# A change to a kernel

A Trainium2 kernel in raw Bass. Each change is traced through the code before it is run; then its result is given, and at the end why.

## The inputs

The reference program's inputs, by name, type and shape:

~~~text
L0_attn_x: float32 [2, 1024, 128]
L0_attn_Wq: float32 [512, 128]
L0_attn_Wk: float32 [512, 128]
L0_attn_Wv: float32 [1024, 128]
L0_attn_Wa: float32 [1024, 128]
L0_attn_ba: float32 [1024]
L0_attn_Wb: float32 [8, 128]
L0_attn_bb: float32 [8]
L0_attn_Wg: float32 [1024, 128]
L0_attn_Wo: float32 [128, 1024]
L0_attn_qc_w: float32 [512, 1, 4]
L0_attn_qc_b: float32 [512]
L0_attn_kc_w: float32 [512, 1, 4]
L0_attn_kc_b: float32 [512]
L0_attn_vc_w: float32 [1024, 1, 4]
L0_attn_vc_b: float32 [1024]
L0_attn_ln_w: float32 [128]
L0_attn_ln_b: float32 [128]
L0_ffn_router_w: float32 [8, 128]
L0_ffn_w1: float32 [128, 1536]
L0_ffn_w2: float32 [1536, 128]
L1_attn_w_kv_down: float32 [128, 128]
L1_attn_w_kv_up: float32 [128, 2048]
L1_attn_w_q: float32 [128, 1024]
L1_attn_w_out: float32 [1024, 128]
L1_ffn_W_router: float32 [128, 8]
L1_ffn_b_router: float32 [8]
L1_ffn_W1: float32 [8, 128, 512]
L1_ffn_b1: float32 [8, 512]
L1_ffn_W2: float32 [8, 512, 128]
L1_ffn_b2: float32 [8, 128]
~~~

## The kernel

This version passes the check below. Parts that the changes do not touch are left out, as marked.

~~~python
from contextlib import ExitStack
import concourse.bass as bass
from concourse import mybir
F32 = mybir.dt.float32
BF16 = mybir.dt.bfloat16
ALU = mybir.AluOpType
ACT = mybir.ActivationFunctionType
AX = mybir.AxisListType
P = 128
B, T, C = 2, 1024, 128
NT = B * T // P
H, DK, DV, TAPS = 8, 64, 128, 4
G = H * DK // P
TS = 64
NS = T // TS
CH = 16
NC = TS // CH
BK = 4
NB = CH // BK
# ... lines 20 to 25 left out
        self.order = list(dict.fromkeys(name.split(".")[0] for name in self.names))
# ... lines 27 to 31 left out
        return vector, sum((item in self.by_vector) == vector for item in filled)
class Chain:
    def __init__(self, engine, semaphore):
        self.engine, self.semaphore, self.count = engine, semaphore, 0
# ... lines 36 to 39 left out
def stage_end(nc, sems):
    numbers = sorted(s.num for s in sems)
    first = [n for n in numbers if n - 1 not in numbers]
    last = [n for n in numbers if n + 1 not in numbers]
    for lo, hi in zip(first, last):
        nc.gpsimd.sem_clear(range(lo, hi + 1))
    nc.all_engine_barrier()
# ... lines 47 to 90 left out
def delta_attention(nc, cst, ps, d, res):
    with ExitStack() as ctx:
        def sb(name, shape, dt=F32):
            return ctx.enter_context(nc.sbuf_tensor(name, shape, dt))
        def sem(name):
            return ctx.enter_context(nc.semaphore(name))
        HB = H * B
        NBLK = TS // BK
        N = B * TS
        HALF = 4 * N
# ... lines 101 to 137 left out
                def _(pool):
                    nc.gpsimd.memset(xT[:, :, 0:PAD], 0.0)
                    nc.gpsimd.memset(xT[:, :, PAD + T:], 0.0)
                    nc.gpsimd.memset(res[:, 0, :], 0.0)
                    make_constants(nc, pool, cst_made, cst)
# ... lines 143 to 168 left out
        last = sb("last", [P, 2, H, DK])
# ... lines 170 to 180 left out
        yT = sb("yT", [C, N])
# ... lines 182 to 189 left out
        every = list(S.values()) + [dve_chain, pool_chain]
# ... lines 191 to 381 left out
        def pool_prepare(pool, ring, f, nx, part, ends_before=0):
# ... lines 383 to 469 left out
        def act_k_rows(act, cc, b, pairs, base=B):
# ... lines 471 to 479 left out
        def act_decays(act, cc, b, base=B):
# ... lines 481 to 484 left out
            nc.scalar.copy(decay[:, B * (cc % 2) + b, :, :], ps[:, 4, :].rearrange("p (g v) -> p g v", g=G)).then_inc(
                S["f_kept"], 1)
        def dve_masks(dve, cc, b, base=B):
# ... lines 488 to 493 left out
            mm.then_inc(S["g_kept"], 1)
            nc.vector.tensor_tensor(qkm[:, B * (cc % 2) + b, :], ps[:, 5, QK_AT:QK_AT + P], cst["causal_head"][:, :],
                                    ALU.mult).then_inc(S["q_kept"], 1)
        GM_AT = [0, 96, 160]
# ... lines 498 to 500 left out
            def _(pe):
                for item in only_pre.names:
                    pe_item(pe, only_pre, 0, 0, item, 0, 0)
                pe.wait_ge(S["copied"], 16)
                for b in range(B):
                    pe_products(pe, 0, b, 0)
                    pe_decays(pe, 0, b, 0)
            @block.scalar
            def _(act):
                for item in only_pre.order:
                    act_item(act, only_pre, 0, 0, item)
                for b in range(B):
                    act_k_rows(act, 0, b, range(G), 0)
                    act_decays(act, 0, b, 0)
            @block.gpsimd
            def _(pool):
                nc.gpsimd.memset(o[:, 1, :, :, :], 0.0)
                pool_prepare(pool, only_pre, 0, 0, "near")
                pool.wait_ge(S["d_done"], 1)
                pool_ends(pool, 0, 0)
                pool.wait_ge(S["last_done"], B)
                pool_prepare(pool, only_pre, 0, 0, 0)
                pool_prepare(pool, only_pre, 0, 0, 1)
            @block.vector
            def _(dve):
                ch = Chain(dve, dve_chain)
                for slot in range(17):
                    dve_slot(dve, ch, only_pre, 0, 0, slot, 0)
                    if slot == 7:
                        scan(ch, nc.vector.tensor_tensor, 0, 0)
                for b in range(B):
                    dve_masks(dve, 0, b, 0)
        stage_end(nc, every)
        with nc.Fori(0, NS // 2) as it:
# ... lines 535 to 537 left out
            with nc.Block() as block:
                @block.tensor
                def _(pe):
# ... lines 541 to 546 left out
                    def start(cc, b):
# ... lines 548 to 556 left out
                        for g in range(G):
                            for half in halves_of_v:
                                mm = pe.matmul(zo[half, :, g, :], lhsT=state[:, b, g, half],
                                               rhs=kq[:, f, b, c, :, :, g, :, :].rearrange("p q i h s -> p (q i) (h s)"),
                                               start=False, stop=(g == G - 1), skip_group_check=True)
                        mm.then_inc(z_ready[b], 1)
                    def turn(cc, b, i):
                        pe.wait_ge(w_ready[b], NB * cc + i + 1)
                        if i < NB - 1:
                            pe.transpose(ps[0:BK * H, 2 + b, 0:P], w[:, b, i, :, :].rearrange("p h s -> p (h s)"),
                                         cst["ident"][:, :]).then_inc(wt_ready[b], 1)
                        else:
                            pe.transpose(ps[:, 2 + b, P:2 * P], w[:, b, :, :, :].rearrange("p i h s -> p (i h s)"),
                                         cst["ident"][:, :]).then_inc(wt_ready[b], 1)
                    def take_off(cc, b, i):
# ... lines 572 to 575 left out
                        lo = BK * H * (i + 1)
                        for half in halves_of_v:
                            mm = pe.matmul(ps[half, b, lo:P], lhsT=wtb[:, b, half], rhs=gm[:, n % 4, i, lo:P], start=False,
                                           stop=True, skip_group_check=True)
                        mm.then_inc(z_ready[b], 1)
                    def finish(cc, b):
# ... lines 582 to 589 left out
                        for g in range(G):
                            mm = pe.matmul(ps[:, 4, g * P:(g + 1) * P], lhsT=kfull[:, n % 4, g, :], rhs=wtf[:, b, :],
                                           start=True, stop=True, skip_group_check=True)
                        mm.then_inc(p_ready[b], 1)
# ... lines 594 to 596 left out
                        pe.matmul(ps[:, b, P:2 * P], lhsT=wtf[:, b, :], rhs=qkm[:, n % 4, :], start=False, stop=True,
                                  skip_group_check=True).then_inc(o_ready[b], 1)
# ... lines 599 to 650 left out
                def _(act):
                    def keep(cc, b, i):
                        act.wait_ge(wt_ready[b], NB * cc + i + 1)
                        if i < NB - 1:
                            nc.scalar.copy(wtb[:, b, :], ps[0:BK * H, 2 + b, 0:P]).then_inc(wt_kept[b], 1)
                        else:
                            if cc >= 1:
                                act.wait_ge(o_ready[b], cc)
                            nc.scalar.copy(wtf[:, b, :], ps[:, 2 + b, P:2 * P]).then_inc(wt_kept[b], 1)
# ... lines 660 to 740 left out
            def _(pe):
                for item in only_post.names:
                    pe_item(pe, only_post, 0, 1, item, 0, NS - 1)
            @block.scalar
            def _(act):
                for item in only_post.order:
                    act_item(act, only_post, 0, 1, item)
            @block.gpsimd
            def _(pool):
                ch = Chain(pool, pool_chain)
                pool_rstd(pool, ch, only_post, 0)
                pool_gate(pool, ch, only_post, 0)
            @block.vector
            def _(dve):
                ch = Chain(dve, dve_chain)
                for slot in range(16):
                    dve_slot(dve, ch, only_post, 0, 1, slot, NS - 1)
def layer_norm(nc, ctx, cst, ps, res, xT, name, loads=(), arrived=(), out=None):
    GT = 4
    groups = range(NT // GT)
    with ExitStack() as own:
        def sb(n, shape, dt=F32):
            return own.enter_context(nc.sbuf_tensor(f"{name}_{n}", shape, dt))
        total, mean, var, std = (sb(n, [P, NT]) for n in ("total", "mean", "var", "std"))
        sq = sb("sq", [P, NT, C])
        centred, squared, summed, rooted, done, turned, stored, chain = (
            ctx.enter_context(nc.semaphore(f"{name}_{n}")) for n in
# ... lines 768 to 771 left out
        with nc.Block() as block:
            @block.sync
            def _(sp):
                for semaphore, pairs in loads:
                    for dst, src in pairs:
                        sp.dma_start(dst, src).then_inc(semaphore, 16)
                for semaphore, transfers in arrived:
                    sp.wait_ge(semaphore, 16 * transfers)
                if out is not None:
                    for g in groups:
                        sp.wait_ge(done, g + 1)
                        sp.dma_start(of(out, g), of(res, g)).then_inc(stored, 16)
                    sp.wait_ge(stored, 16 * len(groups))
            @block.vector
            def _(dve):
# ... lines 787 to 792 left out
                for g in groups:
                    dve.wait_ge(squared, g + 1)
                    nc.vector.tensor_reduce(of(var, g), of(sq, g), axis=AX.X, op=ALU.add).then_inc(summed, 1)
# ... lines 796 to 801 left out
            def _(act):
# ... lines 803 to 805 left out
                for g in groups:
                    act.wait_ge(summed, g + 1)
                    nc.scalar.activation(of(std, g), of(var, g), ACT.Sqrt, bias=cst["eps"][:, 0:1], scale=1.0 / C).then_inc(
                        rooted, 1)
                if xT is not None:
                    for g in groups:
                        act.wait_ge(turned, g + 1)
                        nc.scalar.copy(xT[:, g * GT * P:(g + 1) * GT * P], ps[:, g, :])
            @block.tensor
            def _(pe):
                if xT is not None:
                    for g in groups:
                        pe.wait_ge(done, g + 1)
                        for t in range(GT):
                            mm = pe.transpose(ps[:, g, t * P:(t + 1) * P], res[:, GT * g + t, :], cst["ident"][:, :])
                        mm.then_inc(turned, 1)
NE = 8
TOP = 2
def route(nc, ctx, cst, ps, xT, wr, bias, comb, name):
    with ExitStack() as own:
        def sb(n, shape):
            return own.enter_context(nc.sbuf_tensor(f"{name}_{n}", shape, F32))
        score, shifted, part = sb("score", [P, NT, NE]), sb("shifted", [P, NT, NE]), sb("part", [P, NT, NE])
        above, equal = sb("above", [P, NT, NE, NE]), sb("equal", [P, NT, NE, NE])
        rank, total = sb("rank", [P, NT, NE]), sb("total", [P, NT])
        logits, scored, shift_done, exp_done, chain = (ctx.enter_context(nc.semaphore(f"{name}_{n}")) for n in
# ... lines 832 to 834 left out
        with nc.Block() as block:
            @block.tensor
            def _(pe):
                for n in range(NT):
                    mm = pe.matmul(out[:, n, :], lhsT=xT[:, n * P:(n + 1) * P], rhs=wr[:, :], start=True, stop=True,
                                   skip_group_check=True)
                mm.then_inc(logits, 1)
            @block.scalar
            def _(act):
                if bias is None:
                    act.wait_ge(logits, 1)
                    nc.scalar.activation(score[:, :, :], out, ACT.Sigmoid).then_inc(scored, 1)
                else:
                    act.wait_ge(shift_done, 1)
                    nc.scalar.activation(part[:, :, :], shifted[:, :, :], ACT.Exp).then_inc(exp_done, 1)
            @block.vector
            def _(dve):
# ... lines 852 to 863 left out
                mine = score[:, :, :].unsqueeze(3).to_broadcast(square)
# ... lines 865 to 871 left out
                if bias is not None:
                    dve.wait_ge(exp_done, 1)
# ... lines 874 to 880 left out
def experts(nc, ctx, cst, ps, xT, res, comb, w1, w2, widths, b1, b2, name):
    tiles = [w // P for w in widths]
    first = [sum(tiles[:e]) for e in range(NE + 1)]
    most = max(tiles)
    QT = 4
    PASSES = 2
    with ExitStack() as own:
        def sb(n, shape):
            return own.enter_context(nc.sbuf_tensor(f"{name}_{n}", shape, F32))
# ... lines 890 to 894 left out
        sems = {n: ctx.enter_context(nc.semaphore(f"{name}_{n}")) for n in
                "up rect_a rect_v relu_done kept_v down added start turned turned_kept bias_done chain".split()}
        total = first[NE]
        squared = b1 is None
        with nc.Fori(0, NT // QT // PASSES) as it:
            def part(s):
# ... lines 901 to 906 left out
            with nc.Block() as block:
                @block.tensor
                def _(pe):
# ... lines 910 to 918 left out
                    def down(E):
# ... lines 920 to 927 left out
                        for t in range(QT):
                            for j in range(tiles[e]):
                                mm = pe.matmul(ps[:, 4 + e % 2, t * P:(t + 1) * P], lhsT=hT[:, e % 2, j, t * P:(t + 1) * P],
                                               rhs=w2[:, first[e] + j, :], start=(j == 0), stop=(j == tiles[e] - 1),
                                               skip_group_check=True)
                        mm.then_inc(sems["down"], 1)
                    def bias(s):
                        pe.wait_ge(sems["start"], 1)
                        for t in range(QT):
                            mm = pe.transpose(ps[0:NE, 6, t * P:(t + 1) * P], now[:, s, t, :], cst["ident"][:, :])
                        mm.then_inc(sems["turned"], 1)
                        pe.wait_ge(sems["turned_kept"], s + 1)
                        for t in range(QT):
                            mm = pe.matmul(ps[:, 7, t * P:(t + 1) * P], lhsT=nowT[:, t, :], rhs=b2[:, :], start=True, stop=True,
                                           skip_group_check=True)
                        mm.then_inc(sems["bias_done"], 1)
# ... lines 944 to 955 left out
                def _(act):
                    for E in range(PASSES * NE):
                        e = E % NE
                        if e == 0 and not squared:
                            act.wait_ge(sems["turned"], E // NE + 1)
                            nc.scalar.copy(nowT[:, :, :], ps[0:NE, 6, :].rearrange("p (t e) -> p t e", t=QT)).then_inc(
                                sems["turned_kept"], 1)
                        for m, M in hidden(E):
# ... lines 964 to 968 left out
                            elif m % 2 == 0:
# ... lines 970 to 972 left out
                                nc.scalar.activation(place(e, m), ps[:, m % 4, :], ACT.Relu, bias=b1[:, m:m + 1]).then_inc(
                                    sems["rect_a"], 1)
                @block.vector
                def _(dve):
# ... lines 977 to 992 left out
                    def begin(s):
                        mine = res[:, bass.ts(part(s), QT), :]
                        if squared:
                            ch.step(nc.vector.tensor_copy(acc[:, :, :], mine))
                        else:
                            dve.wait_ge(sems["bias_done"], s + 1)
                            ch.step(nc.vector.tensor_tensor(acc[:, :, :], mine, ps[:, 7, :].rearrange("p (t c) -> p t c", t=QT),
                                                            ALU.add))
                    nc.vector.tensor_copy(now[:, :, :, :], comb[:, bass.ts(it, PASSES * QT), :].rearrange(
# ... lines 1002 to 1005 left out
                    for E in range(PASSES * NE):
# ... lines 1007 to 1011 left out
                            dve.wait_ge(sems["added"], QT * E)
                        for t in range(QT):
                            nc.vector.scalar_tensor_tensor(out=acc[:, t, :], in0=ps[:, 4 + e % 2, t * P:(t + 1) * P],
                                                           scalar=now[:, s, t, e:e + 1], in1=acc[:, t, :], op0=ALU.mult,
                                                           op1=ALU.add).then_inc(sems["added"], 1)
                        if e == NE - 1:
                            dve.wait_ge(sems["added"], QT * (E + 1))
                            ch.step(nc.vector.tensor_copy(res[:, bass.ts(part(s), QT), :], acc[:, :, :]))
                            if s + 1 < PASSES:
                                begin(s + 1)
            stage_end(nc, list(sems.values()))
# ... lines 1023 to 1277 stand in the diff
        @block.sync
        def _(sp):
            for semaphore, pairs in loads:
                for dst, src in pairs:
                    sp.dma_start(dst, src).then_inc(semaphore, 16)
        @block.tensor
# ... lines 1284 to 1291 stand in the diff
        def _(dve):
            for m in range(NT // 4):
                dve.wait_ge(out_done, m + 1)
                part = res[:, 4 * m:4 * m + 4, :]
                nc.vector.tensor_tensor(part, part, ps[:, m, :].rearrange("p (t c) -> p t c", t=4), ALU.add)
F0_WIDTHS = [128] * 4 + [256] * 4
F1_WIDTHS = [512] * NE
def program(nc, d, out):
    with ExitStack() as ctx:
        def sb(name, shape, dt=F32):
            return ctx.enter_context(nc.sbuf_tensor(name, shape, dt))
        ps = ctx.enter_context(nc.psum_tensor("ps", [P, 8, 512], F32))
        cst = {"ident": sb("ident", [P, P]), "centre": sb("centre", [P, P]), "mean_col": sb("mean_col", [P, 1]), "minus_half": sb("minus_half", [P, H]),
               "head_sum": sb("head_sum", [P, 2, P]), "same_head": sb("same_head", [P, P]), "eps": sb("eps", [P, 1]),
               "pair_rows": sb("pair_rows", [P, G]), "lower": sb("lower", [P, NE, NE]),
               "causal_head": sb("causal_head", [P, P]), "above_diag": sb("above_diag", [P, P], BF16),
               "ident16": sb("ident16", [P, P], BF16)}
        stream = sb("stream", [P, 1 + NT, C])
        res = stream[:, 1:, :]
        delta_attention(nc, cst, ps, d, stream)
        xT = sb("xTn", [C, B * T])
# ... lines 1313 to 1319 stand in the diff
            ff = sum(F0_WIDTHS)
            w1, w2, wr = (own.enter_context(nc.sbuf_tensor(n, shape, F32)) for n, shape in
# ... lines 1322 to 1328 stand in the diff
        layer_norm(nc, ctx, cst, ps, res, xT, "n1", arrived=[(attention_loaded, 4)])
        yT = sb("b_yT", [P, NP, B * T])
        softmax_attention(nc, ctx, cst, ps, (wdown, wq, wkv), xT, yT)
        ff = sum(F1_WIDTHS)
        w1, w2, wr = sb("f1_w1", [C, ff]), sb("f1_w2", [P, ff // P, C]), sb("f1_wr", [C, NE])
        b1, b2, br = sb("f1_b1", [P, ff // P]), sb("f1_b2", [NE, C]), sb("f1_br", [P, NE])
        f1_pairs = [(wr[:, :], d["f1_wr"]), (br[:, :], d["f1_br"].partition_broadcast(P)),
                    (w1[:, :].rearrange("c (e f) -> c e f", e=NE), d["f1_w1"]), (w2[:, :, :], d["f1_w2"]),
                    (b1[:, :], d["f1_b1"]), (b2[:, :], d["f1_b2"])]
        project_out(nc, ctx, ps, wout, yT, res, [(f1_loaded, f1_pairs)])
# ... lines 1339 to 1342 left out
def lay_out(i):
# ... lines 1344 to 1347 left out
    chan = lambda v, n: v.reshape(n, P).T
    taps = np.concatenate([a[pre + n + "_w"][:, 0, :] for n in ("qc", "kc", "vc")], 0).T
    rows = lambda w: w.reshape(-1, P, C).transpose(1, 0, 2)
    return {
        "xT": x.transpose(2, 0, 1), "x_tok": x.reshape(B, NT, TS, C).transpose(0, 2, 1, 3).reshape(P, NT, C),
        "WqT": a[pre + "Wq"].T, "WkT": a[pre + "Wk"].T, "WvT": a[pre + "Wv"].T, "WaT": a[pre + "Wa"].T,
        "WgT": a[pre + "Wg"].T, "WbT": a[pre + "Wb"].T,
# ... lines 1355 to 1374 left out
~~~

## The check

Each version is built for the chip and then run in the instruction-level simulator with its race detector on. The run must end, and the outputs must be finite and agree with the reference within bounds. A version can fail by a data race, a semaphore race, a deadlock, NaN or inf, wrong values, a read of memory that it has not written, or a refusal by the build. The simulator fills memory that was never written with NaN and refuses most reads of bytes that still belong to an earlier tile.

## Change 1, to the kernel above

~~~diff
--- before.py
+++ after.py
@@ -1023,255 +1023,249 @@
 AH, AD = 16, 64
 NP = AH // 2
 TT = T // P
+GP = 4
 def softmax_attention(nc, ctx, cst, ps, weights, xT, yT):
+    HD = AH * AD
+    wdown, wq, wkv = weights
     with ExitStack() as own:
         def sb(n, shape, dt=F32):
             return own.enter_context(nc.sbuf_tensor("b_" + n, shape, dt))
         def sem(n):
             return ctx.enter_context(nc.semaphore("b_" + n))
-        HD = AH * AD
-        wdown, wq, wkv = weights
         latT = sb("latT", [P, B * T])
-        pair_w = sb("pair_w", [P, 2, 3, P])
-        qT, kT = sb("qT", [P, 2, B * T]), sb("kT", [P, 2, B * T])
-        v = sb("v", [P, 2, NT, P])
-        prob = sb("prob", [P, 2, T])
-        probT = sb("probT", [P, 4, TT, P])
-        nmax, total, inv = sb("nmax", [P, 4]), sb("total", [P, 4, 2]), sb("inv", [P, 4, 2])
-        spread = sb("spread", [P, 2, 2, AD])
-        recipT = sb("recipT", [P, 2, P])
+        kT = sb("kT", [P, GP, B * T])
+        v = sb("v", [P, GP, B * TT, P])
+        prob = (sb("prob_long", [P, 2, T]), sb("prob_short", [P, 2, T // 2]))
+        probT = (sb("probT_long", [P, 2 * TT + 1, P]), sb("probT_short", [P, TT + 1, P]))
+        nmax, total, inv = sb("nmax", [P, 8]), sb("total", [P, 4, 2]), sb("inv", [P, 2, 2, AD])
         x_row = xT[:, :].rearrange("c (n b t) -> c b n t", b=B, t=TS)
-        y_row = yT[:, :, :].rearrange("c m (n b t) -> c m b n t", b=B, t=TS)
-        lat_kept, lat_done = sem("lat_kept"), sem("lat_done")
-        names = ("picked piece_done piece_kept_a piece_kept_v s_done max_done exp_done pt_done pt_kept_v pt_kept_a "
-                 "recip_done spread_done o_done recip_kept y_done")
-        sems = {n: sem(n) for n in names.split()}
-        PIECES = [(kind, m) for kind in ("q", "k", "v") for m in range(4)]
-        def project(pe, bank, f, piece):
-            kind, m = piece
-            if kind == "q":
-                return pe.matmul(bank, lhsT=pair_w[:, f, 0, :], rhs=x_row[:, m // 2, 8 * (m % 2):8 * (m % 2) + 8, :],
-                                 start=True, stop=True)
-            if kind == "k":
-                return pe.matmul(bank, lhsT=pair_w[:, f, 1, :], rhs=latT[:, m * 512:(m + 1) * 512], start=True, stop=True)
-            for t in range(4):
-                n = 4 * m + t
-                mm = pe.matmul(bank[:, t * P:(t + 1) * P], lhsT=latT[:, n * P:(n + 1) * P], rhs=pair_w[:, f, 2, :],
-                               start=True, stop=True, skip_group_check=True)
-            return mm
-        def keep_qk(bank, f, piece):
-            kind, m = piece
-            if kind == "q":
-                return nc.scalar.mul(qT[:, f, m * 512:(m + 1) * 512], bank, AD ** -0.5)
-            return nc.scalar.copy(kT[:, f, m * 512:(m + 1) * 512], bank)
-        def keep_v(bank, f, piece):
-            m = piece[1]
-            return nc.vector.tensor_copy(v[:, f, 4 * m:4 * m + 4, :], bank.rearrange("p (t c) -> p t c", t=4))
-        def pick(hp, f):
-            for j, (w, at) in enumerate(((wq, 0), (wkv, 0), (wkv, HD))):
-                nc.gpsimd.tensor_copy(pair_w[:, f, j, :], w[:, bass.ds(hp * P + at, P)] if not isinstance(hp, int) else
-                                      w[:, hp * P + at:hp * P + at + P]).then_inc(sems["picked"], 1)
-        with nc.Block() as block:
-            @block.gpsimd
-            def _(pool):
-                nc.gpsimd.memset(wq[:, HD:], 0.0)
-                nc.gpsimd.memset(wkv[:, 2 * HD:], 0.0)
-                pick(0, 0)
-            @block.tensor
-            def _(pe):
-                for m in range(4):
-                    pe.matmul(ps[:, m, :], lhsT=wdown[:, :], rhs=x_row[:, m // 2, 8 * (m % 2):8 * (m % 2) + 8, :], start=True,
-                              stop=True).then_inc(lat_done, 1)
-                pe.wait_ge(sems["picked"], 3)
-                for n, piece in enumerate(PIECES):
-                    if n == 4:
-                        pe.wait_ge(lat_kept, 4)
-                    if n >= 8:
-                        pe.wait_ge(sems["piece_kept_a"], n - 7)
-                    project(pe, ps[:, (n + 4) % 8, :], 0, piece).then_inc(sems["piece_done"], 1)
-            @block.scalar
-            def _(act):
-                for m in range(4):
-                    act.wait_ge(lat_done, m + 1)
-                    nc.scalar.copy(latT[:, m * 512:(m + 1) * 512], ps[:, m, :]).then_inc(lat_kept, 1)
-                for n, piece in enumerate(PIECES[:8]):
-                    act.wait_ge(sems["piece_done"], n + 1)
-                    keep_qk(ps[:, (n + 4) % 8, :], 0, piece).then_inc(sems["piece_kept_a"], 1)
-            @block.vector
-            def _(dve):
-                for n, piece in list(enumerate(PIECES))[8:]:
-                    dve.wait_ge(sems["piece_done"], n + 1)
-                    keep_v(ps[:, (n + 4) % 8, :], 0, piece)
-        stage_end(nc, list(sems.values()))
+        lat_done, lat_kept, piece_done, piece_kept_a, piece_kept_v = (sem(n) for n in (
+            "lat_done", "lat_kept", "piece_done", "piece_kept_a", "piece_kept_v"))
+        s_done, max_done, exp_done, recip_done, t_done, t_kept_a, t_kept_v, o_done, y_done = (sem(n) for n in (
+            "s_done", "max_done", "exp_done", "recip_done", "t_done", "t_kept_a", "t_kept_v", "o_done", "y_done"))
+        every = [lat_done, lat_kept, piece_done, piece_kept_a, piece_kept_v, s_done, max_done, exp_done, recip_done,
+                 t_done, t_kept_a, t_kept_v, o_done, y_done]
         order = [i for k in range(TT // 2) for i in (TT - 1 - k, k)]
-        pairs = [(f, b, i) for f in range(2) for b in range(B) for i in order]
-        W = len(pairs)
-        U = 2 * W
-        UF = U // 2
-        at_step = {f * UF + 2 + 2 * n: (f, n) for f in range(2) for n in range(len(PIECES))}
-        def tiles(u):
-            return pairs[u // 2][2] + 1
-        two_chunks = [sum(tiles(x) > 4 for x in range(u + 1)) for u in range(U)]
-        def turned(u):
-            return u + 1 + two_chunks[u]
-        with nc.Fori(0, NP // 2) as it:
+        units = [(m, b, i) for m in range(GP) for b in range(B) for i in order]
+        W = len(units)
+        def tiles(w):
+            return units[w][2] + 1
+        def short(w):
+            return w % 2
+        def chunks(w):
+            return (2 * tiles(w) + 1 + 3) // 4
+        first_chunk = [sum(chunks(x) for x in range(w)) for w in range(W + 1)]
+        by_scalar = [not short(w) and c % 2 == 0 for w in range(W) for c in range(chunks(w))]
+        def kept_by(g):
+            return by_scalar[g], sum(x == by_scalar[g] for x in by_scalar[:g + 1])
+        def through(w):
+            mine = by_scalar[:first_chunk[w + 1]]
+            return sum(mine), len(mine) - sum(mine)
+        def span_of(w, c):
+            return 4 * c, min(4 * c + 4, 2 * tiles(w) + 1)
+        PIECES = [("q", m, s) for m in range(GP) for s in range(4)] + [("k", m, s) for m in range(GP) for s in range(4)]
+        PIECES += [("v", n, 0) for n in range(B * TT)]
+        def kept_pieces(n):
+            return n % 2 == 0, n // 2 + 1
+        for grp in range(NP // GP):
             with nc.Block() as block:
-                @block.gpsimd
-                def _(pool):
-                    pick(2 * it + 1, 1)
-                    for w in range(W):
-                        if w == W // 2:
-                            pick(2 * it + 2, 0)
-                        pool.wait_ge(sems["recip_done"], w + 1)
-                        if w >= 2:
-                            pool.wait_ge(sems["o_done"], w - 1)
-                        nc.gpsimd.tensor_copy(spread[:, w % 2, :, :], inv[:, w % 4, :].unsqueeze(2).to_broadcast(
-                            [P, 2, AD])).then_inc(sems["spread_done"], 1)
+                def keep(by_act, n):
+                    kind, m, s = PIECES[n]
+                    bank = ps[:, n % 8, :]
+                    if kind == "q":
+                        dst = yT[:, GP * grp + m, s * 512:(s + 1) * 512]
+                        if by_act:
+                            return nc.scalar.mul(dst, bank, AD ** -0.5)
+                        return nc.vector.tensor_scalar(dst, bank, AD ** -0.5, None, ALU.mult)
+                    if kind == "k":
+                        dst, src = kT[:, m, s * 512:(s + 1) * 512], bank
+                    else:
+                        dst, src = v[:, :, m, :], bank.rearrange("p (g c) -> p g c", g=GP)
+                    return nc.scalar.copy(dst, src) if by_act else nc.vector.tensor_copy(dst, src)
                 @block.tensor
                 def _(pe):
-                    def scores(u):
-                        f, b, i = pairs[u // 2]
-                        h = u % 2
-                        if u == UF:
-                            pe.wait_ge(sems["piece_kept_a"], 8)
-                        if u >= 2:
-                            pe.wait_ge(sems["exp_done"], u - 1)
-                        rows = slice(AD * h, AD * h + AD)
-                        n = tiles(u) * P
-                        for c0 in range(0, n, 512):
-                            c1 = min(n, c0 + 512)
-                            last = c1 == n
-                            bank = ps[:, 2 * (u % 2) + c0 // 512, :]
-                            mm = pe.matmul(bank[:, 0:c1 - c0], lhsT=qT[rows, f, b * T + i * P:b * T + (i + 1) * P],
-                                           rhs=kT[rows, f, b * T + c0:b * T + c1], start=True, stop=not last,
-                                           skip_group_check=True)
-                            if last:
-                                mm = pe.matmul(bank[:, c1 - c0 - P:c1 - c0], lhsT=cst["ident16"][:, :],
-                                               rhs=cst["above_diag"][:, :], start=False, stop=True, skip_group_check=True)
-                        mm.then_inc(sems["s_done"], 1)
-                    def piece(u):
-                        f, n = at_step[u]
-                        if n == 0:
-                            pe.wait_ge(sems["picked"], 3 * (f + 1))
-                        a, vv = 8 * f + min(n, 8), 4 * f + max(n - 8, 0)
-                        if n > 8 or (n == 0 and f):
-                            pe.wait_ge(sems["piece_kept_v"], vv)
-                        elif a:
-                            pe.wait_ge(sems["piece_kept_a"], a)
-                        project(pe, ps[:, 7, :], 1 - f, PIECES[n]).then_inc(sems["piece_done"], 1)
-                    def turn(u):
-                        pe.wait_ge(sems["exp_done"], u + 1)
-                        if u >= 1:
-                            pe.wait_ge(sems["pt_kept_v"], u)
-                        for j in range(tiles(u)):
-                            if j == 4 and two_chunks[u] > 1:
-                                pe.wait_ge(sems["pt_kept_a"], two_chunks[u] - 1)
-                            mm = pe.transpose(ps[:, 4 + j // 4, (j % 4) * P:(j % 4 + 1) * P], prob[:, u % 2, j * P:(j + 1) * P],
-                                              cst["ident"][:, :])
-                            if j == min(4, tiles(u)) - 1 or j == tiles(u) - 1:
-                                mm.then_inc(sems["pt_done"], 1)
-                    def values(w):
-                        f, b, i = pairs[w]
-                        pe.wait_ge(sems["pt_kept_v"], 2 * w + 2)
-                        if tiles(2 * w) > 4:
-                            pe.wait_ge(sems["pt_kept_a"], two_chunks[2 * w + 1])
-                        if w == W // 2:
-                            pe.wait_ge(sems["piece_kept_v"], 4)
-                        if w >= 1:
-                            pe.wait_ge(sems["y_done"], w)
-                        for j in range(i + 1):
-                            for h in range(2):
-                                cols = slice(AD * h, AD * h + AD)
-                                pe.matmul(ps[cols, 6, 0:P], lhsT=v[:, f, b * TT + j, cols], rhs=probT[:, (2 * w + h) % 4, j, :],
-                                          start=(j == 0), stop=(j == i), skip_group_check=True)
-                        pe.wait_ge(sems["spread_done"], w + 1)
-                        pe.transpose(ps[:, 6, P:2 * P], spread[:, w % 2, :, :].rearrange("p h c -> p (h c)"),
-                                     cst["ident"][:, :]).then_inc(sems["o_done"], 1)
-                    scores(0)
-                    for u in range(U + 1):
-                        if u + 1 < U:
-                            scores(u + 1)
-                        if u in at_step:
-                            piece(u)
-                        if u < U:
-                            turn(u)
-                        if u >= 2 and u % 2 == 0:
-                            values(u // 2 - 1)
+                    if grp == 0:
+                        for m in range(4):
+                            pe.matmul(ps[:, 4 + m, :], lhsT=wdown[:, :], rhs=x_row[:, m // 2, 8 * (m % 2):8 * (m % 2) + 8, :],
+                                      start=True, stop=True).then_inc(lat_done, 1)
+                    for n, (kind, m, s) in enumerate(PIECES):
+                        bank = ps[:, n % 8, :]
+                        if n >= 8:
+                            by_act, count = kept_pieces(n - 8)
+                            pe.wait_ge(piece_kept_a if by_act else piece_kept_v, count)
+                        if grp == 0 and n == 4:
+                            pe.wait_ge(lat_kept, 4)
+                        if kind == "q":
+                            hp = GP * grp + m
+                            mm = pe.matmul(bank, lhsT=wq[:, hp * P:(hp + 1) * P], rhs=x_row[:, s // 2, 8 * (s % 2):8 * (s % 2) + 8, :],
+                                           start=True, stop=True)
+                        elif kind == "k":
+                            hp = GP * grp + m
+                            mm = pe.matmul(bank, lhsT=wkv[:, hp * P:(hp + 1) * P], rhs=latT[:, s * 512:(s + 1) * 512],
+                                           start=True, stop=True)
+                        else:
+                            mm = pe.matmul(bank, lhsT=latT[:, m * P:(m + 1) * P],
+                                           rhs=wkv[:, HD + GP * P * grp:HD + GP * P * (grp + 1)], start=True, stop=True)
+                        mm.then_inc(piece_done, 1)
                 @block.scalar
                 def _(act):
-                    def exponent(u):
-                        w, h = u // 2, u % 2
-                        n = tiles(u) * P
-                        act.wait_ge(sems["max_done"], u + 1)
-                        if u >= 2:
-                            act.wait_ge(sems["pt_done"], turned(u - 2))
-                        if w >= 4:
-                            act.wait_ge(sems["recip_done"], w - 3)
-                        src = ps[:, 2 * (u % 2):2 * (u % 2) + 2, :].rearrange("p k e -> p (k e)")[:, 0:n]
-                        nc.scalar.activation(prob[:, u % 2, 0:n], src, ACT.Exp, bias=nmax[:, u % 4:u % 4 + 1],
-                                             accum_out=total[:, w % 4, h:h + 1]).then_inc(sems["exp_done"], 1)
-                    for u in range(U + 2):
-                        if u < U:
-                            exponent(u)
-                        if u - 1 in at_step and at_step[u - 1][1] < 8:
-                            f, n = at_step[u - 1]
-                            act.wait_ge(sems["piece_done"], len(PIECES) * f + n + 1)
-                            keep_qk(ps[:, 7, :], 1 - f, PIECES[n]).then_inc(sems["piece_kept_a"], 1)
-                        if 1 <= u <= U and tiles(u - 1) > 4:
-                            x = u - 1
-                            act.wait_ge(sems["pt_done"], turned(x))
-                            if x >= 4:
-                                act.wait_ge(sems["o_done"], x // 2 - 1)
-                            rest = tiles(x) - 4
-                            nc.scalar.copy(probT[:, x % 4, 4:tiles(x), :], ps[:, 5, 0:rest * P].rearrange(
-                                "p (j t) -> p j t", j=rest)).then_inc(sems["pt_kept_a"], 1)
-                        if u >= 3 and u % 2 == 1:
-                            w = (u - 3) // 2
-                            act.wait_ge(sems["o_done"], w + 1)
-                            if w >= 2:
-                                act.wait_ge(sems["y_done"], w - 1)
-                            nc.scalar.copy(recipT[:, w % 2, :], ps[:, 6, P:2 * P]).then_inc(sems["recip_kept"], 1)
+                    if grp == 0:
+                        for m in range(4):
+                            act.wait_ge(lat_done, m + 1)
+                            nc.scalar.copy(latT[:, m * 512:(m + 1) * 512], ps[:, 4 + m, :]).then_inc(lat_kept, 1)
+                    for n in range(0, len(PIECES), 2):
+                        act.wait_ge(piece_done, n + 1)
+                        keep(True, n).then_inc(piece_kept_a, 1)
                 @block.vector
                 def _(dve):
-                    def row_max(u):
-                        n = tiles(u) * P
-                        dve.wait_ge(sems["s_done"], u + 1)
-                        if u >= 4:
-                            dve.wait_ge(sems["exp_done"], u - 3)
-                        src = ps[:, 2 * (u % 2):2 * (u % 2) + 2, :].rearrange("p k e -> p (k e)")[:, 0:n]
-                        nc.vector.tensor_reduce(nmax[:, u % 4:u % 4 + 1], src, axis=AX.X, op=ALU.max, negate=True).then_inc(
-                            sems["max_done"], 1)
-                    row_max(0)
-                    for u in range(U + 2):
-                        if u + 1 < U:
-                            row_max(u + 1)
-                        if u < U:
-                            dve.wait_ge(sems["pt_done"], u + 1 + (two_chunks[u - 1] if u else 0))
-                            if u >= 4:
-                                dve.wait_ge(sems["o_done"], u // 2 - 1)
-                            k = min(4, tiles(u))
-                            nc.vector.tensor_copy(probT[:, u % 4, 0:k, :], ps[:, 4, 0:k * P].rearrange(
-                                "p (j t) -> p j t", j=k)).then_inc(sems["pt_kept_v"], 1)
-                            if u % 2:
-                                w = u // 2
-                                dve.wait_ge(sems["exp_done"], u + 1)
-                                if w >= 4:
-                                    dve.wait_ge(sems["spread_done"], w - 3)
-                                nc.vector.reciprocal(inv[:, w % 4, :], total[:, w % 4, :]).then_inc(sems["recip_done"], 1)
-                        if u in at_step and at_step[u][1] >= 8:
-                            f, n = at_step[u]
-                            dve.wait_ge(sems["piece_done"], len(PIECES) * f + n + 1)
-                            keep_v(ps[:, 7, :], 1 - f, PIECES[n]).then_inc(sems["piece_kept_v"], 1)
-                        if u >= 3 and u % 2 == 1:
-                            w = (u - 3) // 2
-                            f, b, i = pairs[w]
-                            dve.wait_ge(sems["recip_kept"], w + 1)
-                            view = "p (m n t) -> p m n t"
-                            nc.vector.tensor_tensor(y_row[:, bass.ds(2 * it + f, 1), b, 2 * i:2 * i + 2, :],
-                                                    ps[:, 6, 0:P].rearrange(view, m=1, n=2),
-                                                    recipT[:, w % 2, :].rearrange(view, m=1, n=2),
-                                                    ALU.mult).then_inc(sems["y_done"], 1)
-            stage_end(nc, list(sems.values()))
+                    for n in range(1, len(PIECES), 2):
+                        dve.wait_ge(piece_done, n + 1)
+                        keep(False, n).then_inc(piece_kept_v, 1)
+            def scores_of(w, h):
+                if short(w):
+                    return ps[:, 4 + h, 0:tiles(w) * P]
+                return ps[:, 2 * h:2 * h + 2, :].rearrange("p k e -> p (k e)")[:, 0:tiles(w) * P]
+            with nc.Block() as block:
+                @block.tensor
+                def _(pe):
+                    def score_parts(w):
+                        return (tiles(w) + 1) // 2
+                    def scores(w, part):
+                        m, b, i = units[w]
+                        if part == 0 and w >= 2:
+                            pe.wait_ge(exp_done, 2 * (w - 2) + 2)
+                        c0, c1 = 256 * part, min(256 * part + 256, tiles(w) * P)
+                        last = c1 == tiles(w) * P
+                        for h in range(2):
+                            rows = slice(AD * h, AD * h + AD)
+                            mm = pe.matmul(scores_of(w, h)[:, c0:c1], lhsT=yT[rows, GP * grp + m, b * T + i * P:b * T + (i + 1) * P],
+                                           rhs=kT[rows, m, b * T + c0:b * T + c1], start=True, stop=not last,
+                                           skip_group_check=True)
+                        if last:
+                            for h in range(2):
+                                mm = pe.matmul(scores_of(w, h)[:, c1 - P:c1], lhsT=cst["ident16"][:, :],
+                                               rhs=cst["above_diag"][:, :], start=False, stop=True, skip_group_check=True)
+                            mm.then_inc(s_done, 1)
+                    def turn(w, c):
+                        n, g = tiles(w), first_chunk[w] + c
+                        lo, hi = span_of(w, c)
+                        pe.wait_ge(exp_done, 2 * w + (1 if hi <= n else 2))
+                        if g >= 1:
+                            by_act, count = kept_by(g - 1)
+                            pe.wait_ge(t_kept_a if by_act else t_kept_v, count)
+                        for t in range(lo, hi):
+                            out = ps[:, 6, (t - lo) * P:(t - lo + 1) * P]
+                            if t < 2 * n:
+                                mm = pe.transpose(out, prob[short(w)][:, t // n, (t % n) * P:(t % n + 1) * P], cst["ident"][:, :])
+                            else:
+                                pe.wait_ge(recip_done, w + 1)
+                                mm = pe.transpose(out, inv[:, w % 2, :, :].rearrange("p h c -> p (h c)"), cst["ident"][:, :])
+                        mm.then_inc(t_done, 1)
+                    def values(w, j):
+                        m, b, i = units[w]
+                        n = tiles(w)
+                        if j == 0:
+                            a, d = through(w)
+                            pe.wait_ge(t_kept_v, d)
+                            if a:
+                                pe.wait_ge(t_kept_a, a)
+                            if w >= 1:
+                                pe.wait_ge(y_done, w)
+                        for h in range(2):
+                            cols = slice(AD * h, AD * h + AD)
+                            mm = pe.matmul(ps[cols, 7, 0:P], lhsT=v[:, m, b * TT + j, cols], rhs=probT[short(w)][:, h * n + j, :],
+                                           start=(j == 0), stop=(j == n - 1), skip_group_check=True)
+                        if j == n - 1:
+                            mm.then_inc(o_done, 1)
+                    for w in range(2):
+                        for part in range(score_parts(w)):
+                            scores(w, part)
+                    for w in range(W + 1):
+                        ahead = score_parts(w + 2) if w + 2 < W else 0
+                        behind = tiles(w - 1) if w >= 1 else 0
+                        turns = chunks(w) if w < W else 1
+                        for c in range(turns):
+                            if w < W:
+                                turn(w, c)
+                            early = min(turns, 2 if short(w) else 3)
+                            if c < early:
+                                for part in range(ahead * c // early, ahead * (c + 1) // early):
+                                    scores(w + 2, part)
+                            late = turns - early + 1
+                            if c >= early - 1:
+                                for j in range(behind * (c - early + 1) // late, behind * (c - early + 2) // late):
+                                    values(w - 1, j)
+                @block.scalar
+                def _(act):
+                    def exponent(w, h):
+                        act.wait_ge(max_done, 2 * w + h + 1)
+                        if w >= 2:
+                            act.wait_ge(t_done, first_chunk[w - 1])
+                        nc.scalar.activation(prob[short(w)][:, h, 0:tiles(w) * P], scores_of(w, h), ACT.Exp,
+                                             bias=nmax[:, (2 * w + h) % 8:(2 * w + h) % 8 + 1],
+                                             accum_out=total[:, w % 4, h:h + 1]).then_inc(exp_done, 1)
+                    def keep_turned(w, c):
+                        act.wait_ge(t_done, first_chunk[w] + c + 1)
+                        if w >= 2:
+                            act.wait_ge(y_done, w - 1)
+                        lo, hi = span_of(w, c)
+                        nc.scalar.copy(probT[short(w)][:, lo:hi, :], ps[:, 6, 0:(hi - lo) * P].rearrange(
+                            "p (j t) -> p j t", j=hi - lo)).then_inc(t_kept_a, 1)
+                    for h in range(2):
+                        exponent(0, h)
+                    for w in range(W):
+                        mine = [c for c in range(chunks(w)) if by_scalar[first_chunk[w] + c]]
+                        for c in mine[:1]:
+                            keep_turned(w, c)
+                        if w + 1 < W:
+                            exponent(w + 1, 0)
+                        for c in mine[1:2]:
+                            keep_turned(w, c)
+                        if w + 1 < W:
+                            exponent(w + 1, 1)
+                        for c in mine[2:]:
+                            keep_turned(w, c)
+                @block.vector
+                def _(dve):
+                    def row_max(w, h):
+                        dve.wait_ge(s_done, w + 1)
+                        k = (2 * w + h) % 8
+                        nc.vector.tensor_reduce(nmax[:, k:k + 1], scores_of(w, h), axis=AX.X, op=ALU.max, negate=True).then_inc(
+                            max_done, 1)
+                    def keep_turned(w, c):
+                        dve.wait_ge(t_done, first_chunk[w] + c + 1)
+                        if w >= 2 and c <= 1:
+                            dve.wait_ge(y_done, w - 1)
+                        lo, hi = span_of(w, c)
+                        nc.vector.tensor_copy(probT[short(w)][:, lo:hi, :], ps[:, 6, 0:(hi - lo) * P].rearrange(
+                            "p (j t) -> p j t", j=hi - lo)).then_inc(t_kept_v, 1)
+                    def divide(w):
+                        m, b, i = units[w]
+                        dve.wait_ge(o_done, w + 1)
+                        nc.vector.tensor_tensor(yT[:, GP * grp + m, b * T + i * P:b * T + (i + 1) * P], ps[:, 7, 0:P],
+                                                probT[short(w)][:, 2 * tiles(w), :], ALU.mult).then_inc(y_done, 1)
+                    for w in range(2):
+                        for h in range(2):
+                            row_max(w, h)
+                    for w in range(W + 1):
+                        if w < W:
+                            dve.wait_ge(exp_done, 2 * w + 2)
+                            nc.vector.reciprocal(inv[:, w % 2, :, :], total[:, w % 4, :].unsqueeze(2).to_broadcast([P, 2, AD])).then_inc(
+                                recip_done, 1)
+                        mine = [c for c in range(chunks(w)) if not by_scalar[first_chunk[w] + c]] if w < W else []
+                        for c in mine[:1]:
+                            keep_turned(w, c)
+                        if w + 2 < W:
+                            row_max(w + 2, 0)
+                        for c in mine[1:2]:
+                            keep_turned(w, c)
+                        if w + 2 < W:
+                            row_max(w + 2, 1)
+                        for c in mine[2:]:
+                            keep_turned(w, c)
+                        if w >= 1:
+                            divide(w - 1)
+            stage_end(nc, every)
 def project_out(nc, ctx, ps, wout, yT, res, loads):
     out_done = ctx.enter_context(nc.semaphore("b_out_done"))
     with nc.Block() as block:
@@ -1284,8 +1278,10 @@
         def _(pe):
             for n in range(NT):
                 for m in range(NP):
-                    mm = pe.matmul(ps[:, n // 4, (n % 4) * P:(n % 4 + 1) * P], lhsT=yT[:, m, n * P:(n + 1) * P],
-                                   rhs=wout[:, m, :], start=(m == 0), stop=(m == NP - 1), skip_group_check=True)
+                    for b in range(B):
+                        mm = pe.matmul(ps[b * TS:(b + 1) * TS, n // 4, (n % 4) * P:(n % 4 + 1) * P],
+                                       lhsT=yT[:, m, b * T + n * TS:b * T + (n + 1) * TS], rhs=wout[:, m, :], start=(m == 0),
+                                       stop=(m == NP - 1), skip_group_check=True)
                 if n % 4 == 3:
                     mm.then_inc(out_done, 1)
         @block.vector
@@ -1313,7 +1309,7 @@
         comb = sb("comb", [P, NT, NE])
         HD = AH * AD
         wdown, wout = sb("wdown", [C, P]), sb("wout", [P, NP, C])
-        wq, wkv = sb("wq", [C, HD + P]), sb("wkv", [P, 2 * HD + P])
+        wq, wkv = sb("wq", [C, HD]), sb("wkv", [P, 2 * HD])
         f0_loaded, attention_loaded, f1_loaded = (ctx.enter_context(nc.semaphore(n)) for n in
                                                   ("f0_loaded", "attention_loaded", "f1_loaded"))
         with ExitStack() as own:
@@ -1322,7 +1318,7 @@
                           (("f0_w1", [C, ff]), ("f0_w2", [P, ff // P, C]), ("f0_wr", [C, NE])))
             layer_norm(nc, ctx, cst, ps, res, xT, "n0", arrived=[(f0_loaded, 3)], loads=[
                 (f0_loaded, [(wr[:, :], d["f0_wr"]), (w1[:, :], d["f0_w1"]), (w2[:, :, :], d["f0_w2"])]),
-                (attention_loaded, [(wdown[:, :], d["w_kv_down"]), (wq[:, 0:HD], d["w_q"]), (wkv[:, 0:2 * HD], d["w_kv_up"]),
+                (attention_loaded, [(wdown[:, :], d["w_kv_down"]), (wq[:, :], d["w_q"]), (wkv[:, :], d["w_kv_up"]),
                                     (wout[:, :, :], d["w_out"])])])
             route(nc, ctx, cst, ps, xT, wr, None, comb, "r0")
             experts(nc, ctx, cst, ps, xT, res, comb, w1, w2, F0_WIDTHS, None, None, "f0")
~~~

### Trace

1. Hunks.
- `softmax_attention` is rewritten: `GP = 4`, a Python loop over 2 groups with two blocks each. New buffers are `kT [P,4,2048]`, `v [P,4,16,P]`, the `prob` and `probT` pairs, `nmax [P,8]` and `inv [P,2,2,64]`. q is stored in `yT`. Scores use banks 0-3 (long units) and 4-5 (short), transposes bank 6, values bank 7. There are 14 semaphores and one `stage_end` per group.
- `project_out`: one matmul per batch into partitions `b*64`, reading `yT` in (b, t) order.
- `wq` and `wkv` lose their padding, and the loads cover the whole tensors.

2. Space and indices. The old buffers per partition: latT 8, pair_w 3, qT 16, kT 16, v 16, prob 8, probT 16, about 85 KiB. The new ones: latT 8, kT 32, v 32, prob 8+4, probT 8.5+4.5, inv 1, about 98 KiB. The total is not formed here. `order` = 7,0,6,1,5,2,4,3, so even w has 8,7,6,5 tiles and odd w has 1,2,3,4. `prob_short` holds 512 columns and `probT_short` 9 slots = 2·4+1; `probT_long` has 17 = 2·8+1. The largest `wkv` slice ends at 1024+512·2 = 2048, in bounds.

3. First block. There are 48 pieces, piece n in bank n%8. For n=8, `kept_pieces(0)` = (act, 1); for n=9, (dve, 1); for n=47, piece 39 is the DVE's 20th, and 39//2+1 = 20. Bank reuse is closed. The `lat` copies out of banks 4-7 are covered by `pe.wait_ge(lat_kept, 4)` at n=4, which also precedes the first read of `latT` at n=16. All q, k and v slices are written here. No `stage_end` separates the two blocks; the ordering rests on the block exit, whose code is not printed.

4. Score groups. Is a 256-column part with `start=True` harmful inside a shared bank? The Trainium skill, "PSUM — Partial Sum Buffer", states that such a matmul clears the written-bits of the whole bank but keeps the data. For w=0, parts 0-3 write columns 0-1024 of banks 0-1 (h=0) and 2-3 (h=1). The last part sets bits on 768-1024 of its bank, and the mask matmul on `c1 - P:c1` = 896-1024 accumulates there. For 7 tiles the last part is 768-896 and the mask covers the same columns. The two row tiles write different banks. The values come out right.

5. Chunk counts. chunks(w) = (2n+4)//4: n=8→5, 1→1, 7→4, 2→2, 6→4, 3→2, 5→3, 4→3. So `first_chunk` = 0,5,6,10,12,... For w=0 the chunks 0,2,4 go to ACT and 1,3 to DVE; short units go wholly to DVE. `turn` waits `kept_by(g - 1)` before overwriting bank 6, which closes that bank. `values` at j=0 waits `through(w)` and `y_done >= w`, which closes `probT` reads and bank 7.

6. Reuse of `prob`, `inv`, `total`, `nmax`. `exponent(w)` waits `t_done >= first_chunk[w-1]`, meaning all turns of w-2 are done, so the `prob` slot is free. `reciprocal(w)` waits `exp_done >= 2w+2`, and those exps waited on the turns of w-2, so the PE read of `inv[w%2]` is finished. `total[w%4]`: the last turn of w-2 waited `recip_done >= w-1`, which covers w-4. `nmax` slot k was read by exp(w-4); `s_done >= w+1` follows the PE wait `exp_done >= 2(w-2)+2`. These four close. `scores(w)` overwrites banks read by exp(w-2) behind the same wait, and exp follows `max_done`.

7. PE program. w=0: turns=5, early=3, ahead=4: turn(0,0), scores(2,0), turn(0,1), scores(2,1), turn(0,2), scores(2,2..3), turn(0,3), turn(0,4). w=1: turns=1, early=1, late=1: turn(1,0), scores(3), values(0, 0..7). w=2: turns=4, early=3, late=2, behind=1: turn(2,0), scores(4,0), turn(2,1), scores(4,1), turn(2,2), scores(4,2); at c=2 the j range is 0..0, empty; values(1,0) comes after turn(2,3).

8. DVE program. w=0: recip(0), keep(0,1), row_max(2,0), keep(0,3), row_max(2,1). w=1: recip(1), keep(1,0), row_max(3,·), divide(0). w=2: recip(2), keep(2,1) with `y_done >= 1`, row_max(4,0), keep(2,3), row_max(4,1), divide(1).

9. Is there a cycle at w=0? row_max(2,0) needs `s_done >= 3`, sent after turn(0,2). That turn needs keep(0,1), which is earlier on DVE, and `exp_done >= 2`, from the ACT prologue. It is met. turn(0,3) needs ACT keep(0,2), behind exp(1,0), whose `max_done >= 3` comes from the prologue. turn(0,4) needs keep(0,3) and recip(0). ACT runs keep(0,4) after exp(1,1). All proceed.

10. w=1 and w=2. With no ACT chunks at w=1, ACT runs exp(2,0) and exp(2,1), needing `max_done` 5 and 6 (DVE w=0) and `t_done >= 5`. Met. turn(1,0) needs `exp_done >= 4`, keep(0,4) and recip(1). values(0) needs `through(0)` = (3,2); divide(0) gives `y_done` = 1. ACT keep(2,0) waits `y_done >= 1`, met. scores(4,0) needs `exp_done >= 6`, met. row_max(4,0) needs `s_done >= 5`, after turn(2,2), which needs keep(2,1), earlier. ACT keep(2,2) stands behind exp(3,0): `max_done >= 7` from DVE w=1, `t_done >= 6`. Then turn(2,3), values(1,0) with `y_done >= 1`, divide(1).

11. w=3 (2 tiles, 2 chunks, early=2, late=1). PE: turn(3,0), scores(5,0), turn(3,1), scores(5,1), values(2). DVE: recip(3), keep(3,0), row_max(5,0), keep(3,1). row_max(5,0) needs `s_done >= 6`, after turn(3,1), which needs keep(3,0), earlier. Closed. w=7 (3 chunks, unit 9 has one part): at c=0 the range is 0..0, at c=1 part 0; it follows turn(7,1), needing only keep(7,0). w=6 (3 chunks, ACT 0 and 2, DVE 1, ahead=4): `s_done` after turn(6,2), needing keep(6,1), which precedes row_max(8,0). At w=W: early=1, late=1, values(63) runs in full. No cycle appears.

12. `probT` write after read. DVE `keep_turned` waits `y_done >= w-1` at `c <= 1`, its first chunk in both kinds, so divide(w-2) has finished reading. `divide(w)` reads the reciprocal slot: `o_done` follows the PE wait on `through(w)`. `divide` overwrites the q columns of unit w, whose score matmuls precede `o_done` on the PE; the Trainium skill, "TensorE: Matmul & The Clock Gate", states matmuls complete in program order. Each unit alone reads its q tile.

13. Two readers of one bank. row_max(w,1) and exp(w,0) use different banks. ACT and DVE never read bank 6 together, since each turn waits for the previous keep. In group 1 the keeps write fresh `yT` planes after `stage_end`'s barrier.

14. `project_out`. The two batch groups sit on partitions 0-63 and 64-127, different quadrants, which the PSUM page states are independent. Tile n's group ends before n+1 starts. `res` partition b·64+t of tile n matches column `b*T + n*TS + t`, the layout that `x_row` implies. The last `mm` carries `out_done`.

15. Weighing. No race, cycle or wrong index was found in the printed lines. Open points are the SBUF total, about 12 KiB higher, and the block boundary without `stage_end`. The riskiest new access is `divide` overwriting q in `yT`, closed by `dve.wait_ge(o_done, w + 1)`. The forecast is a pass, with a refusal for space the next most likely.

Verdict before the run: it passes the check (chance of passing: 66 in 100).

### Result

The version passed the check. It also gave the right result on a Trainium2 chip.

## Why change 1 passed

A near version deadlocked:

~~~text
DeadlockException: Deadlock detected!
simulate(): machine quiescent with 18 timeline(s) still parked — deadlock:
  core 0 I-4265: parked on SemWait { wait: SyncWait { sync_type: semaphore, id: 194, ant_name: Some("b_t_kept_v"), wait_mode: sem_ge_imm, wait_value: Some(2), wait_reg: None }, receive_overhead_ns: 12 }
  core 0 I-6598: parked on SemWait { wait: SyncWait { sync_type: semaphore, id: 192, ant_name: Some("b_t_done"), wait_mode: sem_ge_imm, wait_value: Some(5), wait_reg: None }, receive_overhead_ns: 8 }
[cut]
~~~

From that version to this one:

~~~diff
--- before.py
+++ after.py
@@ -1188,9 +1188,12 @@
                             if w < W:
                                 turn(w, c)
-                            for k in range((ahead + behind) * c // turns, (ahead + behind) * (c + 1) // turns):
-                                if k < ahead:
-                                    scores(w + 2, k)
-                                else:
-                                    values(w - 1, k - ahead)
+                            early = min(turns, 2 if short(w) else 3)
+                            if c < early:
+                                for part in range(ahead * c // early, ahead * (c + 1) // early):
+                                    scores(w + 2, part)
+                            late = turns - early + 1
+                            if c >= early - 1:
+                                for j in range(behind * (c - early + 1) // late, behind * (c - early + 2) // late):
+                                    values(w - 1, j)
                 @block.scalar
                 def _(act):
@@ -1232,4 +1235,6 @@
                     def keep_turned(w, c):
                         dve.wait_ge(t_done, first_chunk[w] + c + 1)
+                        if w >= 2 and c <= 1:
+                            dve.wait_ge(y_done, w - 1)
                         lo, hi = span_of(w, c)
                         nc.vector.tensor_copy(probT[short(w)][:, lo:hi, :], ps[:, 6, 0:(hi - lo) * P].rearrange(
~~~

The weakest place is the PE issue order. Each engine runs its stream in order (the Trainium skill, "PSUM — Partial Sum Buffer", gives the VectorE queue as strict FIFO), and VectorE places `row_max(w + 2, 0)`, which waits on `s_done`, before its second `keep_turned`. The rule, taken from the code: PE must issue the last part of `scores(w + 2, part)` before any `turn` that needs that second copy.

`early = min(turns, 2 if short(w) else 3)` keeps this. The second copy is chunk 3 of a long unit, needed by turn 4, and chunk 1 of a short unit, needed by turn 2; the scores end after turns 2 and 1 at the latest.

The near version spread the parts over all turns. At w=0 (`ahead` 4, `behind` 0, `turns` 5) the bounds are 0, 0, 1, 2, 3, 4, so part 3, which increments `s_done` to 3, follows turn(0,4). That turn waits on `kept_by(3)`, which is `t_kept_v` ≥ 2: likely I-4265. The copy of chunk 3 stands behind `row_max(2, 0)`, which waits for `s_done` ≥ 3; that wait is not in the printed part of the message. I-6598, `b_t_done` at 5, is likely ScalarE's `keep_turned(0, 4)`, a follower of the cycle. The other hunk of the diff, `dve.wait_ge(y_done, w - 1)`, applies only from w=2 on and plays no part in this cycle.

The trace in hindsight. Steps 7 to 11 decided it; step 9 tests the very cycle of the near version and finds `s_done` ≥ 3 sent after turn(0,2). Step 15 named `divide` as the riskiest access, while the run points to the `early` ordering.

One false detail, step 11: turn(7,1) "needing only keep(7,0)". Its span is 4 to 8 with 4 tiles, so it also waits `exp_done` ≥ 16; ScalarE issues that exponent at w=6, so no cycle follows.

Step 3 rested on the unprinted block exit, and step 2 did not form the SBUF total. The build settles the space doubt. The check found no race at the block boundary, and the chip run gave the right result.

To carry over. When a raw Bass change interleaves a later unit's work between the current unit's steps, write out each engine's stream for the unit with the most chunks. Check that the increment a consumer waits on is issued before any producer wait on work queued behind that consumer's wait.
